# A change to a kernel

A Trainium2 kernel in raw Bass. Each change is traced through the code before it is run; then its result is given, and at the end why.

## The inputs

From the reference program:

~~~python
kernel_name = 'mk_conv_seq_d2_conv_nhwc256_r4_a34858'
~~~

The reference program's inputs, by name, type and shape:

~~~text
x: float32 [16, 16, 16, 64]
L0_conv_w_theta: float32 [64, 8]
L0_conv_w_phi: float32 [64, 8]
L0_conv_w_g: float32 [64, 32]
L0_conv_w_o: float32 [32, 64]
L0_conv_b_o: float32 [64]
L0_conv_sigma: float32 []
L1_conv_W_in: float32 [256, 64]
L1_conv_conv_w: float32 [128, 1, 4]
L1_conv_conv_b: float32 [128]
L1_conv_W_x: float32 [48, 128]
L1_conv_W_dt: float32 [128, 16]
L1_conv_b_dt: float32 [128]
L1_conv_A_log: float32 [128, 16]
L1_conv_Dp: float32 [128]
L1_conv_W_out: float32 [64, 128]
L1_conv_rms_w1: float32 [64]
L1_conv_rms_wf: float32 [64]
L1_conv_ln_w: float32 [64]
L1_conv_ln_b: float32 [64]
~~~

## The kernel

This version passes the check below. Parts that the changes do not touch are left out, as marked.

~~~python
import concourse.bass as bass
from concourse import mybir
from contextlib import ExitStack
F32 = mybir.dt.float32
BF16 = mybir.dt.bfloat16
ALU = mybir.AluOpType
ACT = mybir.ActivationFunctionType
AX = mybir.AxisListType
IMAGES, SIDE, C = 16, 16, 64
L = SIDE * SIDE
POOLED = L // 4
KEY, VAL = C // 8, C // 2
I = 2 * C
N = 16
R = 16
TAPS = 4
DIRS = 4
T = DIRS * L
HALF = T // 2
CHUNKS = L // 128
PADDED = L + 4
EPS = 1e-5
COPIES = 3
# ... lines 24 to 29 stand in the diff
    def __init__(self, pair, offset):
        self.pair, self.offset = pair, offset
        self.num = 2 * pair + offset
        self.buf = offset % 2
    def __add__(self, d):
        return Image(self.pair, self.offset + d)
def at_least(eng, sem, value):
    if not isinstance(value, int) or value > 0:
        eng.wait_ge(sem, value)
def all_at_least(eng, *waits):
    values = [v if isinstance(v, int) else eng.snap(eng.to_reg(v)) for _, v in waits]
    for (sem, _), value in zip(waits, values):
        at_least(eng, sem, value)
def build(nc, a, out):
    ctx = ExitStack()
    with ctx:
# ... lines 46 to 51 left out
        ident = sb("ident", [128, 128])
        w_qkv = sb("w_qkv", [2 * C, 128])
        w_o2 = sb("w_o2", [VAL, 2 * C])
        sigma = sb("sigma", [128, 1])
# ... lines 56 to 62 left out
        conv_b = sb("conv_b", [I, 1])
# ... lines 64 to 69 left out
        w_bc = sb("w_bc", [I, C_ROW + N])
        w_x_dt = sb("w_x_dt", [R, I])
        w_dt = sb("w_dt", [R, I])
        w_step = sb("w_step", [I, I])
# ... lines 74 to 84 left out
        xt = sb("xt", [128, L])
        xb = sb("xb", [128, L])
        theta = sb("theta", [KEY, L])
        phi_p = sb("phi_p", [KEY, POOLED])
        g_p = sb("g_p", [VAL, POOLED])
        gw = sb("gw", [POOLED, 2 * C])
        nmax = sb("nmax", [128, CHUNKS])
        esc = sb("esc", [128, CHUNKS, POOLED])
        esum = sb("esum", [128, CHUNKS])
        erec = sb("erec", [128, CHUNKS])
        attn = sb("attn", [128, CHUNKS, POOLED])
        attn_t = sb("attn_t", [POOLED, L])
        x2 = [sb(f"x2_{q}", [128, L]) for q in range(2)]
        x2sq = sb("x2sq", [C, L])
        ln1 = sb("ln1", [128, L])
        rinv1 = sb("rinv1", [128, L])
        xn = [sb(f"xn_{q}", [128, L]) for q in range(2)]
        xpad = sb("xpad", [128, DIRS, PADDED])
        u = [sb(f"u_{q}", [I, T]) for q in range(2)]
        gate = [sb(f"gate_{q}", [I, L]) for q in range(2)]
        x2l = [sb(f"x2l_{q}", [128, CHUNKS * C]) for q in range(2)]
        absx = sb("absx", [I, T])
        relx = sb("relx", [I, T])
        expx = sb("expx", [I, T])
        onex = sb("onex", [I, T])
        lnx = sb("lnx", [I, T])
        lost = sb("lost", [I, T])
        soft = sb("soft", [I, T])
        step = [sb(f"step_{q}", [I, T]) for q in range(2)]
        du = [sb(f"du_{q}", [I, T]) for q in range(2)]
        b_parts = [sb(f"b_parts_{q}", [SPLIT_ROWS, T], BF16) for q in range(2)]
        c_rows = sb("c_rows", [128, T])
        decay = [sb(f"decay_{r}", [I, DIRS, L]) for r in range(A_RING)]
        state = [sb(f"state_{r}", [I, T]) for r in range(H_RING)]
        c_all = [sb(f"c_all_{r}", [I, T]) for r in range(C_RING)]
        yg = sb("yg", [I, DIRS, L])
        hid = sb("hid", [128, DIRS, CHUNKS * C])
        hidsq = sb("hidsq", [128, DIRS * CHUNKS, C])
        hsum = sb("hsum", [128, DIRS * CHUNKS])
        hln = sb("hln", [128, DIRS * CHUNKS])
        hinv = sb("hinv", [128, DIRS * CHUNKS])
        hnorm = sb("hnorm", [128, DIRS * CHUNKS, C])
# ... lines 127 to 137 left out
        ps_b = [ps(f"ps_b{q}", [128, T]) for q in range(2)]
        ps_y = ps("ps_y", [128, T])
        ps_w = ps("ps_w", [128, T])
        w0, w1 = ps_w[:, 0:HALF], ps_w[:, HALF:T]
        c_dram = [nc.dram_tensor(f"c_dram_{q}", [N, T], F32, kind="Internal").ap() for q in range(2)]
# ... lines 143 to 153 left out
        nmax_done = sem("nmax_done")
        gw_done = sem("gw_done")
# ... lines 156 to 160 left out
        o_done = sem("o_done")
        x2_done = sem("x2_done")
# ... lines 163 to 167 left out
        padded = sem("padded")
        conv_done = sem("conv_done")
        u_done = sem("u_done")
        gate_mm = sem("gate_mm")
        gate_done = sem("gate_done")
        step_mm = sem("step_mm")
# ... lines 174 to 182 left out
        bc_mm = sem("bc_mm")
        hi_done = sem("hi_done")
        c_rows_done = sem("c_rows_done")
        rest1_mm = sem("rest1_mm")
        rest2_mm = sem("rest2_mm")
        mid_done = sem("mid_done")
        lo_done = sem("lo_done")
        c_stored = sem("c_stored")
        x2l_ps = sem("x2l_ps")
        x2l_done = sem("x2l_done")
# ... lines 193 to 199 left out
        yg_done = sem("yg_done")
        out_mm = sem("out_mm")
        hid_done = sem("hid_done")
# ... lines 203 to 228 left out
        loads = [
            (ident[:, :], a["ident"]),
            (w_o2[:, 0:C], a["w_o"]),
            (w_o2[:, C:], a["w_o"]),
            (sigma[:, :], a["sigma"].partition_broadcast(128)),
# ... lines 234 to 243 left out
            (conv_b[:, :], column(a["conv_b"])),
# ... lines 245 to 255 left out
        gapped_loads = [(w_bc[:, 32 * k:32 * k + N], a["w_x_t"][:, R:R + N]) for k in range(COPIES)]
        gapped_loads.append((w_bc[:, C_ROW:C_ROW + N], a["w_x_t"][:, R + N:]))
# ... lines 258 to 261 left out
        def program(eng, setup, attend, project, steps, finish):
# ... lines 263 to 272 left out
            with eng.Fori(0, (IMAGES - 4) // 2) as pair:
                for offset in (2, 3):
                    b = Image(pair, offset)
                    steps(b, b + -1, b + 1, b + 2)
            last = Image(0, IMAGES - 1)
            steps(last + -1, last + -2, last, None)
            steps(last, last + -1, None, None)
            for part in finish(last):
                part()
        @block.sync
        def _(sp):
# ... lines 284 to 289 left out
            def load_x(j):
                all_at_least(sp, (xb_done, j.num), (qkv_done, j.num))
                sp.wait_ge(weights_ready, 1)
                for half in range(2):
                    sp.dma_start(xt[C * half:C * half + C, :], a["x_t"][j.num, :, :]).then_inc(x_loaded, 16)
            def store_c(j):
                all_at_least(sp, (c_rows_done, j.num + 1), (products, N * (j.num - 1)))
                sp.dma_start(c_dram[j.buf], c_rows[C_ROW:C_ROW + N, :]).then_inc(c_stored, 16)
            def load_c(b, n):
                stored_c = [(c_stored, 16 * (b.num + 1))] if n == 0 else []
                all_at_least(sp, *stored_c, (products, N * b.num + n - C_RING + 1))
                sp.dma_start(c_all[n % C_RING][:, :], c_dram[b.buf][n, :].partition_broadcast(128)
                             ).then_inc(c_loaded[n % C_RING], 16)
            def store_out(j):
                sp.wait_ge(ofin_done, j.num + 1)
                sp.wait_ge(weights_ready, 1)
                sp.dma_start(out[j.num, :, :].rearrange("(k p) c -> p k c", p=128), ofin[:, :, :]
                             ).then_inc(stored, 16)
            def attend(j):
                return [lambda: load_x(j)]
            def project(j):
                return [lambda: store_c(j)]
            def finish(j):
                return [lambda: store_out(j)]
# ... lines 314 to 320 stand in the diff
                    if n == 15 and done:
                        store_out(done)
            program(sp, setup, attend, project, steps, finish)
            sp.wait_ge(stored, 16 * IMAGES)
        @block.tensor
        def _(pe):
            mm = nc.tensor.matmul
            def setup():
                pe.wait_ge(weights_in, 16 * N_LOADS)
                mm(w0[:, 0:I], w_x_dt[:, :], w_dt[:, :], start=True, stop=True).then_inc(step_w_done, 1)
                pe.wait_ge(weights_ready, 1)
            def qkv(j):
                pe.wait_ge(x_loaded, 32 * (j.num + 1))
                at_least(pe, lo_done, j.num)
# ... lines 335 to 398 stand in the diff
                        last = mm(w1[:, C * m:C * (m + 1)], yg[:, d, 128 * k:128 * (k + 1)], w_out[:, :],
                                  start=True, stop=True)
                last.then_inc(out_mm, 1)
            def spread_b(b, n):
                if n == 0:
                    pe.wait_ge(lo_done, b.num + 1)
                at_least(pe, scans, N * b.num + n - 1)
                for half in range(2):
                    last = mm(ps_b[n % 2][:, HALF * half:HALF * (half + 1)], pick_b[:, n, :],
# ... lines 408 to 472 stand in the diff
            f = nc.scalar.activation
            def setup():
                act.wait_ge(weights_in, 16 * N_LOADS)
                act.preload_act_table_set(EXP_LN)
                f(a_exp[:, :], a_log[:, :], ACT.Exp).then_inc(a_exp_done, 1)
                act.wait_ge(weights_ready, 1)
            def add_bias(j):
                act.wait_ge(x_loaded, 32 * (j.num + 1))
                at_least(act, x2_done, j.num)
                f(xb[:, :], xt[:, :], ACT.Identity, bias=sigma_b[:, :]).then_inc(xb_done, 1)
            def softmax_exp(j):
                act.wait_ge(nmax_done, j.num + 1)
                at_least(act, attn_done, j.num)
                for k in range(CHUNKS):
                    last = f(esc[:, k, :], w0[:, POOLED * k:POOLED * (k + 1)], ACT.Exp, bias=nmax[:, k:k + 1],
                             accum_out=esum[:, k:k + 1])
                last.then_inc(esc_done, 1)
            def attn_copy(j):
                act.wait_ge(attn_t_ps, j.num + 1)
                at_least(act, o_done, j.num)
                f(attn_t[:, :], w0[0:POOLED, 0:L], ACT.Copy).then_inc(attn_t_done, 1)
            def square(j):
                act.wait_ge(x2_done, j.num + 1)
                at_least(act, ms_done, j.num)
                f(x2sq[:, :], x2[j.buf][0:C, :], ACT.Square).then_inc(x2sq_done, 1)
            def rms_inverse(j):
                act.wait_ge(ms_done, j.num + 1)
                f(ln1[:, :], w0[:, 0:L], ACT.Ln, bias=eps[:, :]).then_inc(ln1_done, 1)
                at_least(act, xn_done, j.num)
                act.wait_ge(ln1_done, j.num + 1)
                f(rinv1[:, :], ln1[:, :], ACT.Exp, scale=-0.5).then_inc(rinv1_done, 1)
            def pad(j):
                act.wait_ge(xn_done, j.num + 1)
                at_least(act, conv_done, 4 * j.num)
                for d in range(DIRS):
                    f(grid(xpad[0:C, d, 3:3 + L]), ordered(xn[j.buf][0:C, :], d), ACT.Copy).then_inc(padded, 1)
# ... lines 509 to 525 stand in the diff
            def softplus_exp(j):
                act.wait_ge(absx_done, j.num + 1)
                at_least(act, rest_done, j.num)
                f(expx[:, :], absx[:, :], ACT.Exp, scale=-1.0).then_inc(expx_done, 1)
                act.wait_ge(expx_done, j.num + 1)
                f(onex[:, :], expx[:, :], ACT.Identity, bias=one[:, :]).then_inc(onex_done, 1)
# ... lines 532 to 545 stand in the diff
                if n == 0:
                    act.wait_ge(step_done, b.num + 1)
                at_least(act, scans, N * b.num + n - A_RING + 1)
                f(decay[n % A_RING][:, :, 1:L], step[b.buf][:, :].rearrange("p (d t) -> p d t", d=DIRS)[:, :, 1:L],
                  ACT.Exp, scale=a_neg[:, n:n + 1]).then_inc(decay_done, 1)
            def hid_inverse(j):
                act.wait_ge(hid_done, j.num + 1)
                at_least(act, hln_done, j.num)
                for d in range(DIRS):
                    for k in range(CHUNKS):
                        m = CHUNKS * d + k
                        last = f(hidsq[:, m, :], hid[:, d, C * k:C * (k + 1)], ACT.Square, accum_out=hsum[:, m:m + 1])
                last.then_inc(hsum_done, 1)
                act.wait_ge(hsum_done, j.num + 1)
                f(hln[:, :], hsum[:, :], ACT.Ln, bias=eps[:, :], scale=1.0 / C).then_inc(hln_done, 1)
                act.wait_ge(hln_done, j.num + 1)
                at_least(act, hnorm_done, j.num)
                f(hinv[:, :], hln[:, :], ACT.Exp, scale=-0.5).then_inc(hinv_done, 1)
            def out_inverse(j):
                act.wait_ge(ovar_done, j.num + 1)
                f(oln[:, :], ovar[:, :], ACT.Ln, bias=eps[:, :], scale=1.0 / C).then_inc(oln_done, 1)
                act.wait_ge(oln_done, j.num + 1)
# ... lines 568 to 608 stand in the diff
            tt = nc.gpsimd.tensor_tensor
            def setup():
                nc.gpsimd.memset(w_bc[:, :], 0.0).then_inc(gaps_zeroed, 1)
                nc.gpsimd.memset(xpad[:, :, :], 0.0).then_inc(zeroed, 1)
                for r in range(A_RING):
                    nc.gpsimd.memset(decay[r][:, :, 0:1], 0.0).then_inc(zeroed, 1)
                pool.wait_ge(weights_ready, 1)
            def soft_sum(j):
                pool.wait_ge(lnx_done, j.num + 1)
                pool.wait_ge(relx_done, j.num + 1)
                at_least(pool, step_done, j.num)
                tt(soft[:, :], lnx[:, :], relx[:, :], ALU.add).then_inc(soft_done, 1)
            def soft_add(j):
# ... lines 622 to 625 left out
                tt(step[j.buf][:, :], soft[:, :], lost[:, :], ALU.add).then_inc(step_done, 1)
            def product(b, n):
                pool.wait_ge(scans, N * b.num + n + 1)
                pool.wait_ge(c_loaded[n % C_RING], 16 * ((N // C_RING) * b.num + n // C_RING + 1))
                tt(state[n % H_RING][:, :], state[n % H_RING][:, :], c_all[n % C_RING][:, :], ALU.mult
                   ).then_inc(products, 1)
            def hid_norm(j):
# ... lines 633 to 635 left out
                tt(hnorm[:, :, :], h8, hinv[:, :].unsqueeze(2).broadcast_to([128, DIRS * CHUNKS, C]), ALU.mult
                   ).then_inc(hnorm_done, 1)
            def out_average(j):
                pool.wait_ge(osum_done, j.num + 1)
                at_least(pool, ocen_done, j.num)
                tt(oavg[:, :, :], osum[:, :, :], wf4_rows[:, :].unsqueeze(1).broadcast_to([128, CHUNKS, C]), ALU.mult
                   ).then_inc(oavg_done, 1)
            def out_square(j):
                pool.wait_ge(ocen_done, j.num + 1)
                at_least(pool, ovar_done, j.num)
                tt(osq[:, :, :], ocen[:, :, :], ocen[:, :, :], ALU.mult).then_inc(osq_done, 1)
            def out_norm(j):
                pool.wait_ge(oinv_done, j.num + 1)
                tt(onorm[:, :, :], ocen[:, :, :], oinv[:, :].unsqueeze(2).broadcast_to([128, CHUNKS, C]), ALU.mult
                   ).then_inc(onorm_done, 1)
                pool.wait_ge(onorm_done, j.num + 1)
                tt(oscaled[:, :, :], onorm[:, :, :], ln_w_rows[:, :].unsqueeze(1).broadcast_to([128, CHUNKS, C]),
                   ALU.mult).then_inc(oscaled_done, 1)
                pool.wait_ge(oscaled_done, j.num + 1)
                at_least(pool, stored, 16 * j.num)
                tt(ofin[:, :, :], oscaled[:, :, :], ln_b_rows[:, :].unsqueeze(1).broadcast_to([128, CHUNKS, C]),
                   ALU.add).then_inc(ofin_done, 1)
            def attend(j):
                return []
            def project(j):
                return [lambda g=g: g(j) for g in (soft_sum, soft_add)]
            def finish(j):
                return [lambda g=g: g(j) for g in (hid_norm, out_average, out_square, out_norm)]
            def steps(b, done, coming, later):
                for n in range(N):
# ... lines 666 to 679 stand in the diff
        @block.vector
        def _(dve):
            v = nc.vector
            def setup():
                v.memset(mean_w[:, :], 1.0 / C).then_inc(zeroed, 1)
                v.memset(eps[:, :], EPS).then_inc(zeroed, 1)
                v.memset(one[:, :], 1.0).then_inc(zeroed, 1)
                v.memset(w_qkv[:, :], 0.0).then_inc(gaps_zeroed, 1)
                v.memset(w_gate[C:, :], 0.0).then_inc(zeroed, 1)
                dve.wait_ge(weights_in, 16 * N_LOADS)
                v.tensor_tensor(sigma_b[:, :], sigma[:, :], b_o2[:, :], ALU.mult)
                for tap2 in range(2):
                    v.scalar_tensor_tensor(w_conv[:, tap2, :], w_in2[:, 0:I], rms1[:, :], tap_rows[:, tap2, :],
                                           ALU.mult, ALU.mult)
                v.tensor_scalar(w_gate[0:C, :], w_in2[0:C, I:2 * I], rms1[0:C, :], None, ALU.mult)
                v.tensor_scalar(diag_d[:, :], ident[:, :], d_skip[:, :], None, ALU.mult)
                v.tensor_scalar(wf4_rows[:, :], wf_rows[:, :], 1.0 / DIRS, None, ALU.mult)
                v.tensor_scalar(neg_ident[:, :], ident[:, :], -1.0, None, ALU.mult)
                v.tensor_copy(pick_b[:, :, :], onehot[:, :].unsqueeze(2).broadcast_to([SPLIT_ROWS, N, 128]))
                dve.wait_ge(a_exp_done, 1)
                v.tensor_scalar(a_neg[:, :], a_exp[:, :], -1.0, None, ALU.mult)
                dve.wait_ge(step_w_done, 1)
                dve.wait_ge(zeroed, A_RING + 5)
                v.tensor_copy(w_step[:, :], w0[:, 0:I]).then_inc(weights_ready, 1)
                dve.wait_ge(weights_ready, 1)
            def pool2x2(dst, src):
                v.tensor_reduce(dst.rearrange("p (h w) -> p h w", h=SIDE // 2),
                                src.rearrange("p (hh dh ww dw) -> p hh ww dh dw", hh=SIDE // 2, dh=2, dw=2),
                                AX.XY, ALU.max)
            def pooling(j):
                dve.wait_ge(qkv_done, j.num + 1)
                at_least(dve, scores_done, j.num)
                pool2x2(phi_p[:, :], w0[PHI:PHI + KEY, 0:L])
                pool2x2(g_p[:, :], w0[G:G + VAL, 0:L])
# ... lines 714 to 724 stand in the diff
                dve.wait_ge(erec_done, j.num + 1)
                at_least(dve, attn_t_ps, j.num)
                v.tensor_tensor(attn[:, :, :], esc[:, :, :], erec[:, :].unsqueeze(2).broadcast_to([128, CHUNKS, POOLED]),
                                ALU.mult).then_inc(attn_done, 1)
            def residual(j):
# ... lines 730 to 736 stand in the diff
                dve.wait_ge(x2_done, j.num + 1)
                at_least(dve, gate_mm, j.num - 1)
                at_least(dve, padded, 2 * DIRS * (j.num - 1))
                v.tensor_tensor(xn[j.buf][:, :], x2[j.buf][:, :], rinv1[:, :], ALU.mult).then_inc(xn_done, 1)
            def soft_rest(j):
                dve.wait_ge(onex_done, j.num + 1)
                at_least(dve, step_done, j.num)
                v.scalar_tensor_tensor(lost[:, :], onex[:, :], 1.0, expx[:, :], ALU.subtract, ALU.subtract, reverse1=True
# ... lines 745 to 756 stand in the diff
                dve.wait_ge(b_all_done, N * b.num + n + 1)
                v.tensor_tensor(ps_b[n % 2][:, :], du[b.buf][:, :], ps_b[n % 2][:, :], ALU.mult
                                ).then_inc(input_done, 1)
                dve.wait_ge(input_done, N * b.num + n + 1)
                dve.wait_ge(decay_done, N * b.num + n + 1)
                at_least(dve, sums, N * b.num + n - H_RING + 1)
                v.tensor_tensor_scan(state[n % H_RING][:, :], decay[n % A_RING][:, :, :].rearrange("p d t -> p (d t)"),
                                     ps_b[n % 2][:, :], 0.0, ALU.mult, ALU.add).then_inc(scans, 1)
            def gated(j):
                dve.wait_ge(sums, N * (j.num + 1))
                dve.wait_ge(gate_done, j.num + 1)
                at_least(dve, out_mm, j.num)
                for d in range(DIRS):
                    v.tensor_tensor(grid(yg[:, d, :]), ordered(ps_y[:, L * d:L * (d + 1)], d), grid(gate[j.buf][:, :]),
                                    ALU.mult).then_inc(yg_done, 1)
            def hidden(j):
                dve.wait_ge(out_mm, j.num + 1)
                dve.wait_ge(x2l_done, j.num + 1)
                at_least(dve, hnorm_done, j.num)
                v.tensor_tensor(hid[:, :, :], w1.rearrange("p (d x) -> p d x", d=DIRS),
                                x2l[j.buf][:, :].unsqueeze(1).broadcast_to([128, DIRS, CHUNKS * C]), ALU.add
                                ).then_inc(hid_done, 1)
            def dir_sum(j):
                dve.wait_ge(hnorm_done, j.num + 1)
                at_least(dve, oavg_done, j.num)
                v.tensor_reduce(osum[:, :, :].rearrange("p k c -> p (k c)"),
                                hnorm[:, :, :].rearrange("p (d k) c -> p (k c) d", d=DIRS), AX.X, ALU.add
                                ).then_inc(osum_done, 1)
            def centre(j):
                dve.wait_ge(oavg_done, j.num + 1)
                v.tensor_reduce(omean[:, :], oavg[:, :, :], AX.X, ALU.add).then_inc(omean_done, 1)
                dve.wait_ge(omean_done, j.num + 1)
                at_least(dve, onorm_done, j.num)
                v.scalar_tensor_tensor(ocen[:, :, :], omean[:, :].unsqueeze(2).broadcast_to([128, CHUNKS, C]), -1.0 / C,
                                       oavg[:, :, :], ALU.mult, ALU.add).then_inc(ocen_done, 1)
            def variance(j):
                dve.wait_ge(osq_done, j.num + 1)
# ... lines 794 to 833 stand in the diff
           L1_conv_W_out, L1_conv_rms_w1, L1_conv_rms_wf, L1_conv_ln_w, L1_conv_ln_b):
    import numpy as np
    import concourse.bacc as bacc
    from concourse.bass_utils import run_bass_kernel_spmd
    x = np.asarray(x)
    arrays = {
        "x_t": x.reshape(IMAGES, L, C).transpose(0, 2, 1),
        "w_theta": L0_conv_w_theta, "w_phi": L0_conv_w_phi, "w_g": L0_conv_w_g, "w_o": L0_conv_w_o,
        "b_o": L0_conv_b_o, "sigma": np.asarray(L0_conv_sigma).reshape(1),
        "w_in_t": np.asarray(L1_conv_W_in).T, "conv_w_t": np.asarray(L1_conv_conv_w).reshape(I, TAPS).T,
        "conv_b": L1_conv_conv_b, "W_x": L1_conv_W_x, "w_x_t": np.asarray(L1_conv_W_x).T,
        "w_dt_t": np.asarray(L1_conv_W_dt).T, "b_dt": L1_conv_b_dt, "A_log": L1_conv_A_log, "Dp": L1_conv_Dp,
        "w_out_t": np.asarray(L1_conv_W_out).T, "rms_w1": L1_conv_rms_w1, "rms_wf": L1_conv_rms_wf,
        "ln_w": L1_conv_ln_w, "ln_b": L1_conv_ln_b,
        "ident": np.eye(128, dtype=np.float32),
# ... lines 849 to 854 left out
    out = nc.dram_tensor("out", (IMAGES, L, C), F32, kind="ExternalOutput").ap()
    build(nc, aps, out)
    r = run_bass_kernel_spmd(nc, [{f"in_{name}": v for name, v in arrays.items()}], core_ids=[0])
    return r.results[0]["out"].reshape(IMAGES, SIDE, SIDE, C)
~~~

## The check

Each version is built for the chip and then run in the instruction-level simulator with its race detector on. The run must end, and the outputs must be finite and agree with the reference within bounds. A version can fail by a data race, a semaphore race, a deadlock, NaN or inf, wrong values, a read of memory that it has not written, or a refusal by the build. The simulator fills memory that was never written with NaN and refuses most reads of bytes that still belong to an earlier tile.

## Change 1, to the kernel above

~~~diff
--- before.py
+++ after.py
@@ -24,6 +24,7 @@
 SPLIT_ROWS = 32 * COPIES
 C_ROW = SPLIT_ROWS
 A_RING, H_RING, C_RING = 4, 8, 4
+LAG = 3
 EXP_LN, SILU = "natural_log_exp_and_others", "silu_and_others"
 THETA, PHI, G = 0, 32, 64
 class Image:
@@ -314,7 +315,7 @@
             def steps(b, done, coming, later):
                 for n in range(N):
                     load_c(b, n)
-                    if n == 3 and later:
+                    if n == 8 and later:
                         load_x(later)
                     if n == 14 and coming:
                         store_c(coming)
@@ -335,64 +336,69 @@
                 mm(w0[:, 0:L], w_qkv[:, :], xt[:, :], start=True, stop=True).then_inc(qkv_done, 1)
             def scores(j):
                 pe.wait_ge(pooled_done, j.num + 1)
-                at_least(pe, x2l_done, j.num)
                 for k in range(CHUNKS):
                     mm(w0[:, POOLED * k:POOLED * (k + 1)], theta[:, 128 * k:128 * (k + 1)], phi_p[:, :],
                        start=True, stop=True)
-                mm(w1[0:POOLED, 0:2 * C], g_p[:, :], w_o2[:, :], start=True, stop=True
+                mm(w0[0:POOLED, 2 * C:4 * C], g_p[:, :], w_o2[:, :], start=True, stop=True
                    ).then_inc(scores_done, 1)
             def attn_turn(j):
                 pe.wait_ge(attn_done, j.num + 1)
+                pe.wait_ge(gw_done, j.num + 1)
                 for k in range(CHUNKS):
                     last = mm(w0[0:POOLED, 128 * k:128 * (k + 1)], attn[:, k, :], ident[:, :], start=True, stop=True)
                 last.then_inc(attn_t_ps, 1)
             def attn_out(j):
                 pe.wait_ge(attn_t_done, j.num + 1)
                 pe.wait_ge(gw_done, j.num + 1)
-                mm(w1[:, 0:L], gw[:, :], attn_t[:, :], start=True, stop=True).then_inc(o_done, 1)
+                mm(w0[:, L:2 * L], gw[:, :], attn_t[:, :], start=True, stop=True).then_inc(o_done, 1)
+            def x2_turn(j):
+                pe.wait_ge(x2_done, j.num + 1)
+                for k in range(CHUNKS):
+                    last = mm(w0[:, L + C * k:L + C * (k + 1)], x2[j.buf][0:C, 128 * k:128 * (k + 1)], ident[0:C, 0:C],
+                              start=True, stop=True)
+                last.then_inc(x2l_ps, 1)
             def mean_square(j):
                 pe.wait_ge(x2sq_done, j.num + 1)
                 mm(w0[:, 0:L], mean_w[:, :], x2sq[:, :], start=True, stop=True).then_inc(ms_done, 1)
             def conv(j, half):
+                pe.wait_ge(padded, 2 * DIRS * j.num + DIRS * (half + 1))
                 if half == 0:
-                    pe.wait_ge(padded, 2 * DIRS * (j.num + 1))
+                    pe.wait_ge(x2l_done, j.num + 1)
+                else:
                     at_least(pe, hid_done, j.num - 1)
                 for tap2 in range(2):
                     mm(ps_w[:, HALF * half:HALF * (half + 1)], w_conv[:, tap2, :],
                        xpad[:, 2 * half:2 * half + 2, 2 * tap2:2 * tap2 + L],
                        start=(tap2 == 0), stop=(tap2 == 1)).then_inc(conv_done, 1)
             def gate_proj(j):
-                pe.wait_ge(u_done, j.num + 1)
+                pe.wait_ge(u_done, 2 * j.num + 1)
                 mm(w0[:, 0:L], w_gate[:, :], xn[j.buf][:, :], start=True, stop=True).then_inc(gate_mm, 1)
-            def step_proj(j, half):
+            def step_proj(j):
                 pe.wait_ge(gate_done, j.num + 1)
-                mm(ps_w[:, HALF * half:HALF * (half + 1)], w_step[:, :], u[j.buf][:, HALF * half:HALF * (half + 1)],
-                   start=True, stop=True).then_inc(step_mm, 1)
-            def bc_proj(j, half):
+                pe.wait_ge(u_done, 2 * (j.num + 1))
+                for half in range(2):
+                    last = mm(ps_w[:, HALF * half:HALF * (half + 1)], w_step[:, :],
+                              u[j.buf][:, HALF * half:HALF * (half + 1)], start=True, stop=True)
+                last.then_inc(step_mm, 1)
+            def bc_proj(j):
                 pe.wait_ge(relx_done, j.num + 1)
-                mm(ps_w[0:C_ROW + N, HALF * half:HALF * (half + 1)], w_bc[:, :],
-                   u[j.buf][:, HALF * half:HALF * (half + 1)], start=True, stop=True).then_inc(bc_mm, 1)
+                for half in range(2):
+                    last = mm(ps_w[0:C_ROW + N, HALF * half:HALF * (half + 1)], w_bc[:, :],
+                              u[j.buf][:, HALF * half:HALF * (half + 1)], start=True, stop=True)
+                last.then_inc(bc_mm, 1)
             def b_rest(j, level):
                 rows = 32 * (COPIES - level)
-                pe.wait_ge(c_rows_done if level == 1 else mid_done, j.num + 1)
+                pe.wait_ge(hi_done if level == 1 else mid_done, j.num + 1)
                 for half in range(2):
                     last = mm(ps_w[0:rows, HALF * half:HALF * (half + 1)], neg_ident[0:SPLIT_ROWS, 0:rows],
                               b_parts[j.buf][:, HALF * half:HALF * (half + 1)], start=False, stop=True,
                               skip_group_check=True)
                 last.then_inc(rest1_mm if level == 1 else rest2_mm, 1)
-            def x2_turn(j):
-                pe.wait_ge(lo_done, j.num + 1)
-                for k in range(CHUNKS):
-                    last = mm(w1[:, C * k:C * (k + 1)], x2[j.buf][0:C, 128 * k:128 * (k + 1)], ident[0:C, 0:C],
-                              start=True, stop=True)
-                last.then_inc(x2l_ps, 1)
             def out_proj(j):
                 pe.wait_ge(yg_done, DIRS * (j.num + 1))
-                if j.offset < IMAGES - 2:
-                    at_least(pe, x2_done, j.num + 3)
-                else:
-                    pe.wait_ge(x2l_done, IMAGES)
-                    at_least(pe, hid_done, j.num)
+                if j.offset < IMAGES - 1:
+                    pe.wait_ge(lo_done, j.num + 2)
+                at_least(pe, hid_done, j.num)
                 for d in range(DIRS):
                     for k in range(CHUNKS):
                         m = CHUNKS * d + k
@@ -408,65 +414,64 @@
                               b_parts[b.buf][:, HALF * half:HALF * (half + 1)], start=True, stop=True)
                 last.then_inc(b_all_done, 1)
             def skip(b):
-                at_least(pe, yg_done, DIRS * b.num)
                 for half in range(2):
                     mm(ps_y[:, HALF * half:HALF * (half + 1)], diag_d[:, :],
-                       u[b.buf][:, HALF * half:HALF * (half + 1)], start=True, stop=False)
+                       u[b.buf][:, HALF * half:HALF * (half + 1)], start=False, stop=False)
             def sum_state(b, n):
                 pe.wait_ge(products, N * b.num + n + 1)
+                if n == 0:
+                    at_least(pe, yg_done, DIRS * b.num)
                 for half in range(2):
                     last = mm(ps_y[:, HALF * half:HALF * (half + 1)], ident[:, :],
                               state[n % H_RING][:, HALF * half:HALF * (half + 1)],
-                              start=False, stop=(n == N - 1))
+                              start=(n == 0), stop=(n == N - 1))
                 last.then_inc(sums, 1)
             def attend(j):
-                return [lambda: qkv(j), lambda: scores(j)]
+                return [lambda: qkv(j)]
             def project(j):
-                return [lambda: attn_turn(j), lambda: attn_out(j), lambda: mean_square(j),
-                        lambda: conv(j, 0), lambda: conv(j, 1), lambda: gate_proj(j),
-                        lambda: step_proj(j, 0), lambda: step_proj(j, 1), lambda: bc_proj(j, 0),
-                        lambda: bc_proj(j, 1), lambda: b_rest(j, 1), lambda: b_rest(j, 2), lambda: x2_turn(j)]
+                return [lambda g=g: g(j) for g in (scores, attn_turn, attn_out, x2_turn, mean_square)] + [
+                    lambda: conv(j, 0), lambda: conv(j, 1), lambda: gate_proj(j), lambda: step_proj(j),
+                    lambda: bc_proj(j), lambda: b_rest(j, 1), lambda: b_rest(j, 2)]
             def finish(j):
-                return [lambda: sum_state(j, N - 2), lambda: sum_state(j, N - 1), lambda: out_proj(j)]
+                return [lambda n=n: sum_state(j, n) for n in range(N - LAG, N)] + [lambda: out_proj(j)]
             def steps(b, done, coming, later):
                 spread_b(b, 0)
                 for n in range(N):
                     if n < N - 1:
                         spread_b(b, n + 1)
-                    if n == 0 and done:
-                        sum_state(done, N - 2)
+                    if n > LAG:
+                        sum_state(b, n - LAG)
+                    elif n < LAG and done:
+                        sum_state(done, N - LAG + n)
                     if n == 0 and coming:
+                        scores(coming)
+                    if n == 2 and coming:
                         attn_turn(coming)
-                    if n == 1 and done:
-                        sum_state(done, N - 1)
-                    if n == 1 and coming:
+                    if n == 3 and coming:
                         attn_out(coming)
-                    if n == 2:
+                    if n == LAG:
+                        sum_state(b, 0)
+                    if n == 4 and done:
+                        out_proj(done)
+                    if n == 5 and coming:
+                        x2_turn(coming)
+                        mean_square(coming)
+                    if n == 6:
                         skip(b)
-                    if n == 12 and coming:
+                    if n in (7, 8) and coming:
+                        conv(coming, n - 7)
+                    if n == 9 and coming:
+                        gate_proj(coming)
+                    if n == 10 and coming:
+                        step_proj(coming)
+                    if n == 11 and coming:
+                        bc_proj(coming)
+                    if n == 13 and coming:
                         b_rest(coming, 1)
-                    if n >= 2:
-                        sum_state(b, n - 2)
-                    if n == 3 and coming:
-                        mean_square(coming)
-                    if n == 3 and done:
-                        out_proj(done)
-                    if n in (5, 6) and coming:
-                        conv(coming, n - 5)
-                    if n == 7 and coming:
-                        gate_proj(coming)
-                    if n in (8, 9) and coming:
-                        step_proj(coming, n - 8)
-                    if n in (10, 11) and coming:
-                        bc_proj(coming, n - 10)
-                    if n == 12 and coming:
+                    if n == 14 and coming:
                         b_rest(coming, 2)
-                    if n == 13 and coming:
-                        x2_turn(coming)
-                    if n == 13 and later:
+                    if n == 15 and later:
                         qkv(later)
-                    if n == 14 and later:
-                        scores(later)
             program(pe, setup, attend, project, steps, finish)
         @block.scalar
         def _(act):
@@ -509,17 +514,19 @@
                     f(grid(xpad[C:, d, 2:2 + L]), ordered(xn[j.buf][C:, :], d), ACT.Copy).then_inc(padded, 1)
             def conv_silu(j):
                 act.preload_act_table_set(SILU)
-                act.wait_ge(conv_done, 4 * (j.num + 1))
+                act.wait_ge(conv_done, 4 * j.num + 2)
                 at_least(act, sums, N * (j.num - 1))
                 at_least(act, du_done, j.num - 1)
-                f(u[j.buf][:, :], ps_w[:, :], ACT.Silu, bias=conv_b[:, :]).then_inc(u_done, 1)
+                f(u[j.buf][:, 0:HALF], w0, ACT.Silu, bias=conv_b[:, :]).then_inc(u_done, 1)
+                act.wait_ge(conv_done, 4 * (j.num + 1))
+                f(u[j.buf][:, HALF:T], w1, ACT.Silu, bias=conv_b[:, :]).then_inc(u_done, 1)
             def gate_silu(j):
                 act.wait_ge(gate_mm, j.num + 1)
                 at_least(act, yg_done, DIRS * (j.num - 1))
                 f(gate[j.buf][:, :], w0[:, 0:L], ACT.Silu).then_inc(gate_done, 1)
                 act.preload_act_table_set(EXP_LN)
             def softplus_in(j):
-                act.wait_ge(step_mm, 2 * (j.num + 1))
+                act.wait_ge(step_mm, j.num + 1)
                 f(absx[:, :], ps_w[:, :], ACT.Abs, bias=b_dt[:, :]).then_inc(absx_done, 1)
                 at_least(act, soft_done, j.num)
                 f(relx[:, :], ps_w[:, :], ACT.Relu, bias=b_dt[:, :]).then_inc(relx_done, 1)
@@ -532,14 +539,18 @@
             def softplus_ln(j):
                 act.wait_ge(onex_done, j.num + 1)
                 f(lnx[:, :], onex[:, :], ACT.Ln).then_inc(lnx_done, 1)
-            def b_split(j):
-                act.wait_ge(bc_mm, 2 * (j.num + 1))
+            def b_hi(j):
+                act.wait_ge(bc_mm, j.num + 1)
                 at_least(act, b_all_done, N * (j.num - 1))
                 f(b_parts[j.buf][:, :], ps_w[0:SPLIT_ROWS, :], ACT.Copy).then_inc(hi_done, 1)
+            def c_copy(j):
+                act.wait_ge(bc_mm, j.num + 1)
                 at_least(act, c_stored, 16 * j.num)
                 f(c_rows[C_ROW:C_ROW + N, :], ps_w[C_ROW:C_ROW + N, :], ACT.Copy).then_inc(c_rows_done, 1)
+            def b_mid(j):
                 act.wait_ge(rest1_mm, j.num + 1)
                 f(b_parts[j.buf][0:64, :], ps_w[0:64, :], ACT.Copy).then_inc(mid_done, 1)
+            def b_lo(j):
                 act.wait_ge(rest2_mm, j.num + 1)
                 f(b_parts[j.buf][0:32, :], ps_w[0:32, :], ACT.Copy).then_inc(lo_done, 1)
             def decays(b, n):
@@ -568,41 +579,44 @@
                 at_least(act, onorm_done, j.num)
                 f(oinv[:, :], oln[:, :], ACT.Exp, scale=-0.5).then_inc(oinv_done, 1)
             def attend(j):
-                return [lambda: add_bias(j), lambda: softmax_exp(j)]
+                return []
             def project(j):
-                return [lambda g=g: g(j) for g in (attn_copy, square, rms_inverse, pad, conv_silu, gate_silu,
-                                                   softplus_in, softplus_exp, softplus_ln, b_split)]
+                return [lambda g=g: g(j) for g in (
+                    add_bias, softmax_exp, attn_copy, square, rms_inverse, pad, conv_silu, gate_silu, softplus_in,
+                    softplus_exp, b_hi, c_copy, softplus_ln, b_mid, b_lo)]
             def finish(j):
                 return [lambda g=g: g(j) for g in (hid_inverse, out_inverse)]
             def steps(b, done, coming, later):
                 for n in range(N):
                     decays(b, n)
-                    if n == 2 and coming:
+                    if n == 3 and coming:
+                        add_bias(coming)
+                        softmax_exp(coming)
+                    if n == 4 and coming:
                         attn_copy(coming)
-                    if n == 4 and coming:
+                    if n == 6 and coming:
                         square(coming)
-                    if n == 5 and coming:
+                    if n == 6 and done:
+                        hid_inverse(done)
+                    if n == 7 and coming:
                         rms_inverse(coming)
-                    if n == 6 and coming:
+                    if n == 8 and coming:
                         pad(coming)
-                    if n == 7 and done:
-                        hid_inverse(done)
-                    if n == 9 and coming:
+                    if n == 11 and coming:
                         conv_silu(coming)
                         gate_silu(coming)
-                    if n == 11 and coming:
-                        softplus_in(coming)
-                        softplus_exp(coming)
-                    if n == 12 and coming:
-                        softplus_ln(coming)
-                    if n == 12 and later:
-                        add_bias(later)
                     if n == 12 and done:
                         out_inverse(done)
                     if n == 13 and coming:
-                        b_split(coming)
-                    if n == 15 and later:
-                        softmax_exp(later)
+                        softplus_in(coming)
+                        softplus_exp(coming)
+                        b_hi(coming)
+                        softplus_ln(coming)
+                    if n == 14 and coming:
+                        c_copy(coming)
+                        b_mid(coming)
+                    if n == 15 and coming:
+                        b_lo(coming)
             program(act, setup, attend, project, steps, finish)
         @block.gpsimd
         def _(pool):
@@ -666,14 +680,14 @@
                     product(b, n)
                     if n == 7 and done:
                         hid_norm(done)
+                    if n == 8 and done:
+                        out_average(done)
                     if n == 9 and done:
-                        out_average(done)
-                    if n == 10 and done:
                         out_square(done)
-                    if n == 11 and coming:
+                    if n == 11 and done:
+                        out_norm(done)
+                    if n == 12 and coming:
                         soft_sum(coming)
-                    if n == 12 and done:
-                        out_norm(done)
                     if n == 13 and coming:
                         soft_add(coming)
             program(pool, setup, attend, project, steps, finish)
@@ -714,11 +728,11 @@
                 v.tensor_copy(theta[:, :], w0[THETA:THETA + KEY, 0:L]).then_inc(pooled_done, 1)
             def row_max(j):
                 dve.wait_ge(scores_done, j.num + 1)
+                at_least(dve, o_done, j.num)
+                v.tensor_copy(gw[:, :], w0[0:POOLED, 2 * C:4 * C]).then_inc(gw_done, 1)
                 at_least(dve, esc_done, j.num)
                 v.tensor_reduce(nmax[:, :], w0[:, 0:CHUNKS * POOLED].rearrange("p (k m) -> p k m", k=CHUNKS), AX.X,
                                 ALU.max, negate=True).then_inc(nmax_done, 1)
-                at_least(dve, o_done, j.num)
-                v.tensor_copy(gw[:, :], w1[0:POOLED, 0:2 * C]).then_inc(gw_done, 1)
             def attn_norm(j):
                 dve.wait_ge(esc_done, j.num + 1)
                 v.reciprocal(erec[:, :], esum[:, :]).then_inc(erec_done, 1)
@@ -730,7 +744,7 @@
                 dve.wait_ge(o_done, j.num + 1)
                 dve.wait_ge(xb_done, j.num + 1)
                 at_least(dve, x2l_ps, j.num - 1)
-                v.scalar_tensor_tensor(x2[j.buf][:, :], w1[:, 0:L], sigma[:, :], xb[:, :], ALU.mult, ALU.add
+                v.scalar_tensor_tensor(x2[j.buf][:, :], w0[:, L:2 * L], sigma[:, :], xb[:, :], ALU.mult, ALU.add
                                        ).then_inc(x2_done, 1)
             def rms(j):
                 dve.wait_ge(rinv1_done, j.num + 1)
@@ -745,12 +759,13 @@
                                        ).then_inc(rest_done, 1)
             def scan_weight(j):
                 dve.wait_ge(step_done, j.num + 1)
-                dve.wait_ge(u_done, j.num + 1)
+                dve.wait_ge(u_done, 2 * (j.num + 1))
                 at_least(dve, input_done, N * (j.num - 1))
                 v.tensor_tensor(du[j.buf][:, :], step[j.buf][:, :], u[j.buf][:, :], ALU.mult).then_inc(du_done, 1)
             def x2_copy(j):
                 dve.wait_ge(x2l_ps, j.num + 1)
-                v.tensor_copy(x2l[j.buf][:, :], w1[:, 0:CHUNKS * C]).then_inc(x2l_done, 1)
+                at_least(dve, hid_done, j.num - 1)
+                v.tensor_copy(x2l[j.buf][:, :], w0[:, L:L + CHUNKS * C]).then_inc(x2l_done, 1)
             def scan(b, n):
                 if n == 0:
                     dve.wait_ge(du_done, b.num + 1)
@@ -794,40 +809,40 @@
                 at_least(dve, oln_done, j.num)
                 v.tensor_reduce(ovar[:, :], osq[:, :, :], AX.X, ALU.add).then_inc(ovar_done, 1)
             def attend(j):
-                return [lambda g=g: g(j) for g in (pooling, row_max, attn_norm)]
+                return []
             def project(j):
-                return [lambda g=g: g(j) for g in (residual, rms, soft_rest, x2_copy, scan_weight)]
+                return [lambda g=g: g(j) for g in (pooling, row_max, attn_norm, residual, rms, x2_copy, soft_rest,
+                                                   scan_weight)]
             def finish(j):
                 return [lambda g=g: g(j) for g in (gated, hidden, dir_sum, centre, variance)]
             def steps(b, done, coming, later):
                 for n in range(N):
                     scan(b, n)
-                    if n == 1 and done:
+                    if n == 0 and coming:
+                        pooling(coming)
+                    if n == 1 and coming:
+                        row_max(coming)
+                    if n == 2 and coming:
+                        attn_norm(coming)
+                    if n == 3 and done:
                         gated(done)
-                    if n == 1 and coming:
+                    if n == 4 and coming:
                         residual(coming)
-                    if n == 3 and done:
+                    if n == 5 and done:
                         hidden(done)
-                    if n == 4 and coming:
+                    if n == 6 and coming:
                         rms(coming)
+                        x2_copy(coming)
                     if n == 8 and done:
                         dir_sum(done)
+                    if n == 9 and done:
+                        centre(done)
                     if n == 10 and done:
-                        centre(done)
-                    if n == 11 and coming:
-                        soft_rest(coming)
-                    if n == 11 and done:
                         variance(done)
                     if n == 13 and coming:
-                        x2_copy(coming)
-                    if n == 13 and later:
-                        pooling(later)
-                    if n == 14 and later:
-                        row_max(later)
-                    if n == 14 and coming:
+                        soft_rest(coming)
+                    if n == 15 and coming:
                         scan_weight(coming)
-                    if n == 15 and later:
-                        attn_norm(later)
             program(dve, setup, attend, project, steps, finish)
 def kernel(x, L0_conv_w_theta, L0_conv_w_phi, L0_conv_w_g, L0_conv_w_o, L0_conv_b_o, L0_conv_sigma, L1_conv_W_in,
            L1_conv_conv_w, L1_conv_conv_b, L1_conv_W_x, L1_conv_W_dt, L1_conv_b_dt, L1_conv_A_log, L1_conv_Dp,
~~~

### Trace

1. The diff, in order.
- `LAG = 3` is new.
- SP: `load_x(later)` moves from n=3 to n=8.
- PE: `scores`, `attn_out` and `x2_turn` leave w1 for w0 columns 128:256 and 256:512. `conv`, `gate_proj`, `step_proj`, `bc_proj` and `b_rest` get new waits and counts. `out_proj` waits on `lo_done` and `hid_done`. `skip` loses `start=True`; `sum_state(b, 0)` gains it. `steps` is rescheduled.
- ACT: `conv_silu` is split in two, `b_split` in four, and the softmax moves into the current step.
- Pool: tail pieces move.
- DVE: the `gw` copy goes first, `residual` and `x2_copy` read w0, and the schedule moves.

2. Sum counts. For image b, n=3 issues state 0, and n=4..15 issue `sum_state(b, n - LAG)`, states 1..12. The next step's n=0,1,2 issue 13,14,15, and `finish` does the same for the last image. That is 16 increments in order. The scan's ring wait at n=7 asks `sums` >= 16b, met by state 15 of the previous image at PE n=2; at n=15 it asks 16b+8, met by states 0..7, issued by PE n=10.

3. Does `skip` with `start=False` lose or pollute data? State 0 runs at n=3 with `start=(n == 0)` on both 512-column banks of ps_y, clearing and setting the bits. `skip(b)` at n=6 follows state 3 and adds. No other start touches ps_y before state 15. Before state 0, `yg_done` >= 4b holds PE until `gated(done)` has read ps_y. `gated` needs `sums` 16b, reached at PE n=2, ahead of that wait. u[b.buf] is rewritten only after `sums` >= 16(j-1), which follows the skip in PE order. Sound.

4. w0 through attention. qkv fills columns 0:256 and `pooling` reads them. `scores` waits `pooled_done`, then writes 0:128 and 128:256 of w0. DVE copies gw, then reduces and increments `nmax_done`; ACT reads w0 only after that, so the two reads do not meet given VectorE's FIFO order. `attn_turn` waits both `attn_done` (after `esc_done`) and `gw_done`. ACT copies 0:256, and `attn_out` waits `attn_t_done` before writing 256:512. `residual` reads after `o_done`. `x2_turn` waits `x2_done`. Each engine handoff of this bank carries a wait.

5. Does `x2_copy` read w0 columns 256:384 while PE runs `mean_square` in the same bank, or ACT reads it for Ln? `x2_turn` is followed at once by `mean_square`, and nothing there waits for the copy. On DVE, however, `x2_copy` stands after `rms`, in both `project` and n=6, and `rms` waits `rinv1_done`. That follows `ln1_done`, which follows `ms_done`. Both other accesses are therefore finished. `conv` half 0 then waits `x2l_done`. The order closes it. x2l[buf] is also read by `hidden(j-2)`, at n=5 on the same DVE, with `hid_done` >= j-1 waited.

6. Convolution. The pad loop increments twice per direction, C: rows and 0:C rows alike. `padded` 8j+4 means directions 0 and 1 are complete, exactly xpad[:, 0:2] for half 0; half 1 asks 8j+8. Half 0 gives `conv_done` 4j+2, and ACT reads w0 while PE writes w1, a different bank. `gate_proj` waits `u_done` 2j+1 before overwriting w0; `step_proj` waits 2j+2. `scan_weight` asks 2(j+1). `step_mm` and `bc_mm` now rise once per image and their readers ask j+1.

7. w1. `out_proj(done)` at n=4 waits `lo_done` done+2, meaning image b's last ps_w read. `hidden(done)` reads at n=5; conv half 1 of image done+2 waits `hid_done` >= done+1. For image 14 the count is 16, reachable. Image 15 skips the wait, having no successor, and its own `lo_done` lies long before.

8. `b_rest(j, 1)` used to wait `c_rows_done`; now `hi_done`. Can it clash with `c_copy`, which ACT issues later? Level 1 writes `rows` = 64, partitions 0:64, and level 2 writes 0:32. `c_copy` reads partitions 96:112. The bytes are disjoint, but the banks are the same. The Trainium skill's PSUM page says a collision is per bank × 32-partition quadrant, and that different quadrants of one bank measured clean; quadrants 0 and 1 against quadrant 3 differ. The remaining exposure is a checker that counts whole banks. The matmuls accumulate on bits set by `bc_proj`, with no start between. The next overwrite, qkv, waits `lo_done`, incremented after `c_copy` on ACT.

9. Cycles, start of a step. PE n=0 waits DVE n=0 `pooling`, whose scan 0 needs of PE's work in this step only `spread_b(b, 0)`, already issued. PE n=2 waits DVE n=2 and ACT n=3; `decays(b, 3)` needs `scans` >= 16b. PE n=3 waits ACT n=4 (`scans` 16b+1), then DVE n=3, whose scan 3 has its spread from PE n=2. PE n=5 waits ACT n=6, needing 16b+3. ACT n=6 also needs `hidden` at DVE n=5, fed by `out_proj` at PE n=4. DVE n=6 waits ACT n=7, fed by PE n=5. No cycle.

10. Cycles, later. PE n=7 waits ACT n=8 (16b+5). PE n=9 waits ACT n=11 (16b+8), with spreads through 10 issued. Pool n=7 waits ACT n=6; DVE n=8 waits Pool n=7; DVE n=9 and Pool n=8,9 alternate forwards. Pool n=11 `out_norm` waits ACT n=12 (16b+9), which needs `gate_mm` from PE n=9. PE n=11 waits ACT n=13's Relu (16b+10), while needing only products 9. Pool n=12 waits `softplus_ln`, after `b_hi`, after PE n=11. PE n=13 needs product 11 and `hi_done`; PE n=14 needs product 12 and ACT n=14; PE n=15 needs product 13 and `b_lo`. Pool has soft_add at n=13 waiting DVE n=13, whose spread came at PE n=12. All edges run forward.

11. SP. At n=8 `load_x(later)` asks `xb_done` and `qkv_done` for coming: ACT n=3 and the previous step. PE uses x at n=15 and ACT in the next step. `store_c` at n=14 waits ACT n=14, which needs at most 16b+11 scans; load_c 14 is already out. The prologue lines are left out; with `attend` reduced to `qkv` and `load_x`, the lists match in any order that suited the earlier `lo_done` wait.

12. Weighing: counts, accumulation bits, handoffs and cycles all close. The riskiest new access is `c_copy` beside `b_rest`, closed by `rows = 32 * (COPIES - level)` against `C_ROW` = 96, separate quadrants. The forecast is a pass, with residual doubt on how bank sharing is checked.

Verdict before the run: it passes the check (chance of passing: 82 in 100).

### Result

The version passed the check.

## Why change 1 passed

A near version failed with a data race:

~~~text
PsumBankConflict: PSUM bank conflict (core 0): Activation READ(ps_w) and the earlier DVE READ(ps_w) both use PSUM bank 6, partitions 0-31, and nothing orders them: the earlier instruction is DVE instruction #20 and engine Activation is only synchronized with DVE instructions through #19.
Prior Instruction I-2921 : DVE TensorCopy out=[dt.float32@gw_set:[[128, 64], [1, 128]]] in=[dt.float32@ps_w_set+128:[[1024, 64], [1, 128]]]  update:S[gw_done]++1
[cut]
~~~

From that version to this one (the hunks that bear on the fault; 4 others are left out):

~~~diff
--- before.py
+++ after.py
@@ -729,9 +729,9 @@
             def row_max(j):
                 dve.wait_ge(scores_done, j.num + 1)
+                at_least(dve, o_done, j.num)
+                v.tensor_copy(gw[:, :], w0[0:POOLED, 2 * C:4 * C]).then_inc(gw_done, 1)
                 at_least(dve, esc_done, j.num)
                 v.tensor_reduce(nmax[:, :], w0[:, 0:CHUNKS * POOLED].rearrange("p (k m) -> p k m", k=CHUNKS), AX.X,
                                 ALU.max, negate=True).then_inc(nmax_done, 1)
-                at_least(dve, o_done, j.num)
-                v.tensor_copy(gw[:, :], w0[0:POOLED, 2 * C:4 * C]).then_inc(gw_done, 1)
             def attn_norm(j):
                 dve.wait_ge(esc_done, j.num + 1)
~~~

The easiest place to break is w0, one PSUM bank now shared by the scores (columns 0:128) and the `gw` source (columns 128:256). ACT enters it in `softmax_exp` after `nmax_done`. In this version `row_max` issues `v.tensor_copy(gw[:, :], w0[0:POOLED, 2 * C:4 * C])` first. The reduce that increments `nmax_done` comes second, and VectorE is strict FIFO, so the signal covers both reads.

The near version copied after the reduce. The message names I-2921, the `gw` TensorCopy, as DVE instruction #20, with Activation synchronized only through #19. That is likely the reduce, and the ACT reader is likely `softmax_exp`, since its record is cut. Nothing then ordered the two reads on bank 6, partitions 0-31. Disjoint columns do not help.

The rule stands in both the message and the Trainium skill's PSUM page: two engines on one bank and 32-partition quadrant must be ordered, reads against reads included. That page measured ScalarE-read with VectorE-read raising the error on trn2; this kernel on a chip is not run.

The other new sharers are ordered too: `attn_turn` waits `gw_done`, and `x2_copy` stands behind `rms`, whose `rinv1_done` wait follows the Ln read.

The trace in hindsight. The forecast was right. Step 4 decided it: copy first, `nmax_done` second, ACT only after that, which is exactly the order the near version lacked. Step 12 ranked `c_copy` beside `b_rest` as riskiest, while the near run failed at the pair closed in step 4; both are closed by printed lines. The doubt about a checker "that counts whole banks" is settled for the simulator: the message reports partitions 0-31, and partitions 0:64 against 96:112 of the same banks passed. Step 11's words on the prologue rested on left-out lines; the pass shows those lists ran through in the simulator.

To carry over. When results of different readers are moved into one PSUM bank, check that the semaphore releasing the second engine is incremented after the first engine's last read of that bank and quadrant, even if both only read and the columns differ.
